# A change to a kernel

A Trainium2 kernel in Tile. Each change is traced through the code before it is run; then its result is given, and at the end why.

## The inputs

The reference program's inputs, by name, type and shape:

~~~text
x: float32 [4, 256, 256]
ctx_1024: float32 [4, 4096, 256]
mask_BxS2_bk0: bool [4, 4096]
L0_xattn_Wq_w: float32 [1024, 256]
L0_xattn_Wq_b: float32 [1024]
L0_xattn_out_w: float32 [256, 1024]
L0_xattn_out_b: float32 [256]
L0_attn_pos: float32 [511, 1, 256]
L0_attn_in_proj_weight: float32 [768, 256]
L0_attn_in_proj_bias: float32 [768]
L0_attn_pos_proj_weight: float32 [256, 256]
L0_attn_pos_proj_bias: float32 [256]
L0_attn_out_proj_weight: float32 [256, 256]
L0_attn_out_proj_bias: float32 [256]
L0_attn_r_w_bias: float32 [16, 16]
L0_attn_r_r_bias: float32 [16, 16]
L0_ffn_g_shared: float32 [256]
L0_ffn_W1_s: float32 [2, 256, 1024]
L0_ffn_b1_s: float32 [2, 1024]
L0_ffn_W2_s: float32 [2, 1024, 256]
L0_ffn_b2_s: float32 [2, 256]
L0_ffn_g_routed: float32 [256]
L0_ffn_W1_r: float32 [8, 256, 1024]
L0_ffn_b1_r: float32 [8, 1024]
L0_ffn_W2_r: float32 [8, 1024, 256]
L0_ffn_b2_r: float32 [8, 256]
L0_ffn_centroids: float32 [256, 8]
L1_xattn_Wq: float32 [256, 256]
L1_xattn_bq: float32 [256]
L1_xattn_Wkv: float32 [256, 512]
L1_xattn_bkv: float32 [512]
L1_xattn_Wo: float32 [256, 256]
L1_xattn_bo: float32 [256]
L1_attn_Wq: float32 [256, 256]
L1_attn_bq: float32 [256]
L1_attn_Wk: float32 [256, 256]
L1_attn_bk: float32 [256]
L1_attn_Wv: float32 [256, 256]
L1_attn_bv: float32 [256]
L1_attn_Wo: float32 [256, 256]
L1_attn_bo: float32 [256]
L1_attn_W1: float32 [256, 1024]
L1_attn_b1: float32 [1024]
L1_attn_W2: float32 [1024, 256]
L1_attn_b2: float32 [256]
L1_attn_g1: float32 [256]
L1_attn_beta1: float32 [256]
L1_attn_g2: float32 [256]
L1_attn_beta2: float32 [256]
L1_ffn_Wq: float32 [256, 256]
L1_ffn_bq: float32 [256]
L1_ffn_Wk: float32 [256, 256]
L1_ffn_bk: float32 [256]
L1_ffn_Wv: float32 [256, 256]
L1_ffn_bv: float32 [256]
L1_ffn_Wo: float32 [256, 256]
L1_ffn_bo: float32 [256]
L1_ffn_g1: float32 [256]
L1_ffn_be1: float32 [256]
L1_ffn_g2: float32 [256]
L1_ffn_be2: float32 [256]
L1_ffn_Wg: float32 [256, 8]
L1_ffn_bg: float32 [8]
L1_ffn_We: float32 [8, 256, 256]
L1_ffn_bexp: float32 [8, 256]
~~~

## The kernel

This version passes the check below. Parts that the changes do not touch are left out, as marked.

~~~python
from contextlib import ExitStack
import numpy as np
import concourse.bacc as bacc
import concourse.bass as bass
import concourse.tile as tile
from concourse import mybir
from concourse.bass_utils import run_bass_kernel_spmd
from concourse.masks import make_identity
F32 = mybir.dt.float32
U8 = mybir.dt.uint8
AF = mybir.ActivationFunctionType
ALU = mybir.AluOpType
AX = mybir.AxisListType
P = 128
B = 4
S = 256
NT = B * S
TT = NT // P
D = 256
DC = D // P
NK = 4096
H = 16
HD = D // H
G = 4
SLAB = 512
NS = NK // SLAB
KC = NK // P
FF = 1024
FC = FF // P
NE = 8
SLOT_TILES = (2 * NT + NE * (P - 1)) // P
EPS = 1e-5
EPS_RMS = float(np.finfo(np.float32).eps)
MASKED = -1e30
UNITS = 4
UNIT_MASK = (HD, 0)
UNIT_MAX = (HD + 1, 1)
VW = HD + 1
# ... lines 39 to 56 left out
COL_AT, N_COLS = _at(COLS)
ROW_AT, N_ROWS = _at(ROWS)
CONST_AT, N_CONSTS = _at(CONSTS)
class Net:
# ... lines 61 to 66 left out
        self.small = pool("small", 2)
        self.act = None
        self.n = 0
        self.turn = 0
        self.ident = self.const.tile([P, P], F32, name="ident")
        make_identity(nc, self.ident)
        self.cols = self.const.tile([P, N_COLS], F32, name="cols")
# ... lines 74 to 76 left out
        self.ones = self.const.tile([1, P], F32, name="ones")
# ... lines 78 to 80 left out
    def block(self, ctx, name, sc=(2, 2), mm=3):
        psum = bass.MemoryType.PSUM
        new = lambda n, bufs, **kw: ctx.enter_context(
            self.tc.tile_pool(name=f"{name}_{n}", bufs=bufs, reuse_waits="tile", **kw)
        )
        self.ps_sc = new("ps_sc", sc[0], space=psum)
        self.sc_banks = sc[1]
        self.ps_mm = new("ps_mm", mm, space=psum)
        self.ps_o = new("ps_o", 1, space=psum)
        self.act = new("sb", 1)
        return self.act
    def col(self, name, i=0):
        at = COL_AT[name].start + i
        return self.cols[:, at : at + 1]
    def row(self, name):
        at = ROW_AT[name]
        n = at.stop - at.start
        return self.load(self.act, name, [1, n], self.a["rows"][:, at])
    def konst(self, name):
        return self.consts[:, CONST_AT[name]]
    def name(self, what):
        self.n += 1
        return f"{what}_{self.n}"
    def mm_tile(self, what="mm"):
        return self.ps_mm.tile([P, 512], F32, tag="mm", name=self.name(what))
    def sc_tile(self, what="sc"):
        return self.ps_sc.tile([P, self.sc_banks, 512], F32, tag="sc", name=self.name(what))
    def load(self, pool, name, shape, src, tag=None, bufs=None):
# ... lines 109 to 111 left out
    def load_w(self, pool, name, tag=None, bufs=None):
        src = self.a[name]
        k, n = src.shape
        return self.load(pool, name, [P, k // P, n], src.rearrange("(k p) n -> p k n", p=P), tag, bufs)
    def evacuate(self, dst, src, bias=None):
        self.turn ^= 1
        if self.turn:
            if bias is None:
                self.nc.vector.tensor_copy(dst, src)
            else:
                self.nc.vector.tensor_scalar(dst, src, bias, None, ALU.add)
        elif bias is None:
            self.nc.scalar.copy(dst, src)
        else:
            self.nc.scalar.activation(dst, src, AF.Identity, bias=bias)
    def contract(self, out, pairs, bias=None):
        nc = self.nc
        if bias is not None:
            pairs = [*pairs, (self.ones[:, : out.shape[0]], bias)]
        for i, (w, m) in enumerate(pairs):
            nc.tensor.matmul(out, w, m, start=i == 0, stop=i == len(pairs) - 1)
    def rsqrt(self, v, eps):
        nc = self.nc
        n = v.shape[1]
        tiles = [self.small.tile([P, n], F32, tag=f"rs{i}", name=self.name(f"rs{i}")) for i in range(4)]
        ve, s, r, t = tiles
# ... lines 138 to 146 left out
    def normed(self, x, out, tiles=range(TT)):
        nc = self.nc
        n = len(tiles)
        stats = self.small.tile([P, n, 6], F32, tag="bn", name=self.name("bn"))
        mv = self.small.tile([P, n, 2], F32, tag="mv", name=self.name("mv"))
        for k, i in enumerate(tiles):
            nc.vector.bn_stats(stats[:, k, :], x[:, i, :])
            nc.vector.bn_aggr(mv[:, k, :], stats[:, k, :])
        rstd = self.rsqrt(mv[:, :, 1], EPS)
        for k, i in enumerate(tiles):
            nc.vector.tensor_scalar(
                out[:, i, :], x[:, i, :], mv[:, k, 0:1], rstd[:, k : k + 1], ALU.subtract, ALU.mult
            )
        return out
    def tokens(self, what, pool=None, bufs=None):
        return (pool or self.act).tile([P, TT, D], F32, tag=what, name=self.name(what), bufs=bufs)
    def transposed(self, src, what, scale=None, shift=None, pool=None):
        nc = self.nc
        out = (pool or self.act).tile([P, DC, NT], F32, tag=what, name=self.name(what))
        for q in range(TT // 4):
            for c in range(DC):
                ps = self.mm_tile("tr")
                for k in range(4):
                    nc.tensor.transpose(
                        ps[:, k * P : (k + 1) * P], src[:, 4 * q + k, c * P : (c + 1) * P], self.ident
                    )
                dst = out[:, c, q * 512 : (q + 1) * 512]
                if scale is None:
                    self.evacuate(dst, ps)
                elif shift is None:
                    nc.vector.tensor_scalar(dst, ps, self.col(scale, c), None, ALU.mult)
                else:
                    nc.vector.tensor_scalar(dst, ps, self.col(scale, c), self.col(shift, c), ALU.mult, ALU.add)
# ... lines 180 to 199 stand in the diff
    def halves(self, dsts, ps, bias, m, scalar_only=False):
        nc = self.nc
        for half, dst in enumerate(dsts):
            b, own = self.col(bias, 2 * m + half), self.col("half", half)
            if half and not scalar_only:
# ... lines 205 to 222 stand in the diff
        out = []
        for half in range(2):
            out.append(pool.tile([P, S // P, P], F32, tag=f"negm{half}", name=self.name("negm")))
            self.nc.gpsimd.memset(out[half], 0.0)
        return out
    def turned(self, ps, src):
        for t in range(S // P):
            self.nc.tensor.transpose(ps[:, t * P : (t + 1) * P], src[:, t, :], self.ident)
        return ps[:, :S]
    def sums(self, pool, acc, o):
        nc = self.nc
        ps = acc[:, S : S + 4 * (S // P)]
        for t in range(S // P):
            nc.tensor.matmul(
                ps[:, 4 * t : 4 * t + 4], o[:, t * P : (t + 1) * P], self.konst("pick"), start=True, stop=True
            )
        rec = pool.tile([P, S // P, 4], F32, tag="rec", name=self.name("rec"), bufs=2)
        nc.vector.reciprocal(rec, ps.rearrange("p (t j) -> p t j", j=4))
        wide = pool.tile([P, S // P, P], F32, tag="wide", name=self.name("wide"), bufs=2)
        nc.gpsimd.tensor_copy(
# ... lines 243 to 321 stand in the diff
        into(first + i, ps[:, :D])
    def l0_xattn(self, x):
        nc, a = self.nc, self.a
        with ExitStack() as ctx:
            pool = self.block(ctx, "x0")
            wq = self.load_w(pool, "x0_wqT")
            xn = self.normed(x, self.tokens("xn"))
            xT = self.transposed(xn, "xT")
            qT = pool.tile([P, 8, NT], F32, name="x0_qT")
            for p in range(8):
                for n in range(2):
                    ps = self.mm_tile("q")
                    cols = slice(n * 512, (n + 1) * 512)
                    self.contract(ps, [(wq[:, k, p * P : (p + 1) * P], xT[:, k, cols]) for k in range(DC)])
                    self.evacuate(qT[:, p, cols], ps, self.col("x0_qb", p))
            wo = self.load_w(pool, "x0_woT")
            x_out = x
            brow = self.load(pool, "x0_qb", [1, 1024], a["x0_qb"])
            ob = self.row("x0_ob")
            for b in range(B):
                prod = self.sc_tile("gram")
                for n in range(4):
                    t = pool.tile([P, 8, D + 1], F32, tag="ctx", name=self.name("ctx"), bufs=3)
# ... lines 345 to 366 left out
                sums = pool.tile([1, 2, 1024], F32, tag="sums", name=self.name("sums"), bufs=2)
# ... lines 368 to 418 left out
    def l0_attn(self, x):
        nc, a = self.nc, self.a
        with ExitStack() as ctx:
# ... lines 422 to 431 left out
            NR = 2 * B - 1
# ... lines 433 to 462 left out
                ps = self.mm_tile("bd")
# ... lines 464 to 515 left out
        mul, add = ALU.mult, ALU.add
        n = [0]
        def new(shape, dtype=F32, into=pool):
            n[0] += 1
            return into.tile(shape, dtype, name=self.name(f"place{n[0]}"))
        by_expert = lambda t: t.unsqueeze(1).to_broadcast([P, TT, NE])
        flat = chosen.rearrange("p t e -> p (t e)")
        ps = self.mm_tile("rank")
        nc.tensor.matmul(ps[:, : TT * NE], self.konst("below"), flat, start=True, stop=True)
        nc.tensor.matmul(ps[:, TT * NE : 2 * TT * NE], self.all_ones, flat, start=True, stop=True)
        sums = ps[:, : 2 * TT * NE].rearrange("p (a t e) -> p a t e", a=2, e=NE)
# ... lines 527 to 532 left out
        step = new([P, NE, NE])
# ... lines 534 to 537 left out
        tiles, base, end = new([P, NE]), new([P, NE]), new([P, NE])
# ... lines 539 to 545 left out
        nc.vector.scalar_tensor_tensor(pos, by_expert(base), float(P), pos, op0=mul, op1=add)
        slots = new([P, 2, TT], mybir.dt.uint32, into=kept)
        shares = new([P, 2, TT], into=kept)
        wide = lambda t: t.unsqueeze(2).to_broadcast([P, TT, NE])
        for side, (shift, pick) in enumerate(((-2.0 * SLOT_TILES * P, ALU.min), (1.0, ALU.max))):
# ... lines 551 to 561 left out
            past, self.konst("tiles").unsqueeze(2).to_broadcast(every), end.unsqueeze(1).to_broadcast(every), ALU.is_ge
# ... lines 563 to 567 left out
            past, expert.unsqueeze(2).to_broadcast(every), self.konst("tiles")[:, :NE].unsqueeze(1).to_broadcast(every),
# ... lines 569 to 571 left out
        where = new([P, SLOT_TILES], mybir.dt.int32, into=kept)
        nc.vector.tensor_copy(where, expert)
        each = [P, SLOT_TILES, FC, NE]
        part = pool.tile(each, F32, tag="h", name=self.name("part"), bufs=2)
        first = self.cols[:, COL_AT["f0_b1"]][:, : NE * FC].rearrange("p (e f) -> p f e", f=FC)
# ... lines 577 to 579 left out
        bias = new([P, SLOT_TILES, FC], into=kept)
        nc.vector.tensor_reduce(bias, part, AX.X, add)
        return slots, shares, where, bias
    def l0_ffn(self, x):
        nc, a = self.nc, self.a
        with ExitStack() as ctx:
# ... lines 586 to 600 left out
            with self.tc.tile_pool(name="f0_shared", bufs=1, reuse_waits="tile") as first:
# ... lines 602 to 621 left out
                total = self.small.tile([P, TT], F32, tag="total", name=self.name("total"))
# ... lines 623 to 645 left out
                    ps = self.mm_tile("gT")
                    nc.tensor.transpose(ps[: NE + 2, :P], gates[:, i, :], self.ident)
                    gT = self.small.tile([NE + 2, P], F32, tag="gT", name=self.name("gT"))
                    nc.scalar.copy(gT, ps[: NE + 2, :P])
                    ps = self.mm_tile("b2")
# ... lines 651 to 680 left out
            tiles = ctx.enter_context(self.tc.tile_pool(name="f0_tiles", bufs=1, reuse_waits="tile"))
# ... lines 682 to 684 left out
                src = tiles.tile([P, D], F32, tag="row", name=self.name("row"), bufs=4)
# ... lines 686 to 719 left out
                ps = self.mm_tile("ro")
# ... lines 721 to 749 left out
    def l1_xattn(self, x):
        nc, a = self.nc, self.a
        UN = B * UNITS
        STEPS = KC // 2
        ALL = UN * STEPS
        AHEAD = STEPS + 2
        HALF = NK // 2
        with ExitStack() as ctx:
# ... lines 758 to 769 left out
            with self.tc.tile_pool(name="x1_in", bufs=1, reuse_waits="tile") as first:
# ... lines 771 to 782 left out
            main = ctx.enter_context(self.tc.tile_pool(name="x1_main", bufs=1, reuse_waits="tile"))
# ... lines 784 to 857 left out
                qm[un] = main.tile([P, S], F32, tag="qm", name=self.name("qm"), bufs=2)
                nc.vector.tensor_add(qm[un], self.turned(self.mm_tile("nm"), negm[u % 2]), q[:, b, u, :])
            def into(i, ps):
                nc.vector.tensor_add(x[:, i, :], ps, x[:, i, :])
# ... lines 862 to 888 left out
                sc_bank, mm_bank = lambda: self.sc_tile()[:, 0, :], lambda: self.mm_tile("mx")
# ... lines 890 to 898 left out
                    probs[j] = main.tile([P, 512], F32, tag="probs", name=self.name("probs"), bufs=8)
# ... lines 900 to 902 left out
                        mx[un2] = main.tile([P, S // P, 4, NS], F32, tag="mx", name=self.name("mx"), bufs=2)
                    nc.vector.tensor_reduce(mx[un2][:, k2 % 2, j, k2 // 2 : k2 // 2 + 1], bd[j], AX.X, ALU.max)
            def weigh(t, probs, acc):
                un, k = divmod(t, STEPS)
                b, u = divmod(un, UNITS)
                for c in range(2):
                    chunk = 2 * k + c
                    for j in range(4):
                        at = (chunk % VC * H + 8 * (u // 2) + 4 * (u % 2) + j) * VW
                        nc.tensor.matmul(
# ... lines 913 to 917 left out
                            tile_position=(0, 32 * j),
                        )
            with self.tc.manual_schedule():
# ... lines 921 to 924 left out
                last = acc = rec = None
                for t in range(-AHEAD, ALL + 2):
                    probs, o = {}, None
                    on, ahead = 0 <= t < ALL, t + AHEAD < ALL
# ... lines 929 to 934 left out
                    if last:
                        if (t - 1) % STEPS == 0:
                            acc = self.ps_o.tile([P, 512], F32, tag="o", name=self.name("acc"))
                        weigh(t - 1, last, acc)
                        if t % STEPS == 0:
                            o = main.tile([P, S], F32, tag="osb", name=self.name("osb"), bufs=2)
                            nc.scalar.copy(o, acc[:, :S])
                    if on and ahead:
                        rows(t, (2, 3), (0, 1), probs)
                    fill(t)
                    un, k = divmod(t + AHEAD, STEPS)
                    if k == STEPS - 1 and un < UN:
                        close_maxima(un)
                    if k == 0 and 0 < un <= UN:
                        turn_maxima(un - 1)
                    if rec is not None:
                        b, u = divmod(rec[0], UNITS)
                        nc.vector.tensor_mul(q[:, b, u, :], rec[1], self.turned(self.mm_tile("rec"), rec[2]))
                        rec = None
                        if u == UNITS - 1:
                            for i in range(S // P):
                                self.project_out(q[:, b], wo, ob, i, into, 2 * b)
                    if o is not None:
# ... lines 958 to 1126 stand in the diff
        net = Net(ctx, tc, a, out)
        x = net.tokens("x", net.res)
        tiled = lambda ap: ap.rearrange("(t p) d -> p t d", p=P)
# ... lines 1130 to 1136 stand in the diff
    return out.reshape(H * 32, w.shape[1])
def _heads_col(b):
    out = np.zeros((H, 32), b.dtype)
    out[:, :HD] = b.reshape(H, HD)
    return out.reshape(G, P).T
def _pairs(w):
    return w.reshape(*w.shape[:-1], -1, 2)[..., ::-1].reshape(w.shape)
def _col(b):
    return b.reshape(-1, P).T
def _constants():
    out = np.zeros((P, N_CONSTS), np.float32)
    at = lambda name: out[:, CONST_AT[name]]
    p = np.arange(P)
    at("pick")[32 * np.arange(4) + HD, np.arange(4)] = 1.0
    at("heads")[p, p // HD] = 1.0
    e = np.arange(NE * NE)
    at("before")[:, e % NE < e // NE] = 1.0
    at("below")[:] = p[:, None] < p[None, :]
    at("bounds")[:] = P * np.arange(NE)
    at("tiles")[:] = np.arange(SLOT_TILES)
    return out
def _turns():
    turns = np.zeros((P, 2, 2, S), np.float32)
# ... lines 1160 to 1163 left out
    for half in range(2):
        for j in range(4):
            for i in range(HD):
                row = 32 * j + HD * half + i
# ... lines 1168 to 1173 left out
def _unit_col(b, one=None):
    out = np.zeros((UNITS, 4, 32), np.float32)
    for u in range(UNITS):
        low = HD * (u % 2)
# ... lines 1178 to 1188 left out
    cols = {
        "x0_qb": _col(i["L0_xattn_Wq_b"]),
        "a0_qb": _col(in_b[:D]), "a0_rr": _col(i["L0_attn_r_r_bias"]), "a0_pb": _col(i["L0_attn_pos_proj_bias"]),
        "f0_gs": _col(i["L0_ffn_g_shared"]), "f0_gr": _col(i["L0_ffn_g_routed"]),
        "f0_b1": _col(np.concatenate([i["L0_ffn_b1_r"], i["L0_ffn_b1_s"]])),
        "half": _halves(), "one": _unit_col(np.zeros(H * HD), UNIT_MAX)[:, :2],
# ... lines 1195 to 1204 left out
    rows = {
        "x0_ob": i["L0_xattn_out_b"], "a0_ob": i["L0_attn_out_proj_bias"],
        "x1_ob": i["L1_xattn_bo"], "a1_ob": i["L1_attn_bo"], "a1_b2": i["L1_attn_b2"],
        "f1_ob": i["L1_ffn_bo"], "f1_bg": i["L1_ffn_bg"],
    }
    row = lambda *parts: np.concatenate([p.reshape(-1) for p in parts])[None, :]
# ... lines 1211 to 1256 left out
~~~

## The check

Each version is built for the chip and then run in the instruction-level simulator with its race detector on. The run must end, and the outputs must be finite and agree with the reference within bounds. A version can fail by a data race, a semaphore race, a deadlock, NaN or inf, wrong values, a read of memory that it has not written, or a refusal by the build. The simulator fills memory that was never written with NaN and refuses most reads of bytes that still belong to an earlier tile. Tile gives a tile its slot at its first write; tiles of one tag take their slots in the order in which the code first writes them, while other ready work may be reordered; a deadlock over slots is found when the kernel is built. The race detector takes semaphore waits and drains, with what follows from them, as order. Queue order serves between TensorE's matmuls and transposes, except in the row-tile case below; on another engine it does not order a compute instruction's write after an earlier compute instruction's read, whatever the distance. It also counts as data races, when nothing orders them, two engines on one PSUM bank and 32-partition quadrant, reads included; two matmuls from different row tiles of one tiling mode into one bank and quadrant; and two Pool instructions in which different Q7 cores both read or both write the same 16 partitions, the cores being counted from each operand's start partition. A wait on an engine's compute instruction covers its earlier compute instructions. Most reads of SBUF or PSUM bytes last written under another tensor's name are refused, padding included.

## Change 1, to the kernel above

~~~diff
--- before.py
+++ after.py
@@ -180,20 +180,21 @@
         return out
     def top2(self, score, logit, pool=None):
         nc = self.nc
-        shape = [P, TT, NE, NE]
+        n = score.shape[1]
+        shape = [P, n, NE, NE]
         pool = pool or self.act
         more, same = (pool.tile(shape, F32, tag=f"top{i}", name=self.name(f"top{i}")) for i in range(2))
         other = lambda t: t.unsqueeze(2).to_broadcast(shape)
         own = lambda t: t.unsqueeze(3).to_broadcast(shape)
         flat = lambda t: t.rearrange("p t e j -> p t (e j)")
-        before = self.konst("before").unsqueeze(1).to_broadcast([P, TT, NE * NE])
+        before = self.konst("before").unsqueeze(1).to_broadcast([P, n, NE * NE])
         nc.vector.tensor_tensor(more, other(logit), own(logit), ALU.is_gt)
         nc.vector.tensor_tensor(same, other(score), own(score), ALU.is_equal)
-        step = pool.tile([P, TT, NE * NE], F32, tag="top2", name=self.name("top2"))
+        step = pool.tile([P, n, NE * NE], F32, tag="top2", name=self.name("top2"))
         nc.vector.tensor_tensor(step, before, flat(more), ALU.subtract)
         nc.vector.tensor_mul(step, step, flat(same))
         nc.vector.tensor_add(step, step, flat(more))
-        rank = self.small.tile([P, TT, NE], F32, tag="rank", name=self.name("rank"))
+        rank = pool.tile([P, n, NE], F32, tag="rank", name=self.name("rank"))
         nc.vector.tensor_reduce(rank, step.rearrange("p t (e j) -> p t e j", j=NE), AX.X, ALU.add)
         nc.vector.tensor_scalar(rank, rank, 2.0, None, ALU.is_lt)
         return rank
@@ -205,18 +206,11 @@
                 nc.vector.tensor_scalar(dst, ps, own, b, ALU.mult, ALU.add)
             else:
                 nc.scalar.activation(dst, ps, AF.Identity, bias=b, scale=own)
-    def project_heads(self, w, x, bias, out):
-        for n in range(x.shape[2] // 512):
-            cols = slice(n * 512, (n + 1) * 512)
-            for m in range(DC):
-                ps = self.mm_tile("ph")
-                self.contract(ps, [(w[:, k, m * P : (m + 1) * P], x[:, k, cols]) for k in range(DC)])
-                self.halves([out[:, 2 * m + h, cols] for h in range(2)], ps, bias, m)
     def output_row(self, w, value_bias, bias):
         ps = self.mm_tile("ob")
         pairs = [(self.col(value_bias, u), w[:, u, :]) for u in range(UNITS)]
-        self.contract(ps[0:1, :D], [*pairs, (self.ones[:, :1], self.row(bias))])
-        row = self.act.tile([1, D], F32, tag="ob", name=self.name("ob"))
+        row = self.row(bias)
+        self.contract(ps[0:1, :D], [*pairs, (self.ones[:, :1], row)])
         self.nc.scalar.copy(row, ps[0:1, :D])
         return row
     def negated_maxima(self, pool):
@@ -243,79 +237,6 @@
             wide.rearrange("p t (j c) -> p t j c", c=32), rec.unsqueeze(3).to_broadcast([P, S // P, 4, 32])
         )
         return wide
-    def self_attention(self, pool, q, k, v, out, project):
-        nc = self.nc
-        UN = B * UNITS
-        negm = self.negated_maxima(pool)
-        qm, probs, accs, os, recs = {}, {}, {}, {}, {}
-        at = lambda un: (un % UNITS, slice(un // UNITS * S, (un // UNITS + 1) * S))
-        def quad(i, low):
-            heads = (0, 1) if low else (2, 3)
-            others = (2, 3) if low else (0, 1)
-            i2 = i + 2
-            sc = {j: self.sc_tile() for j in heads} if 0 <= i < UN else {}
-            bd = {j: self.mm_tile("mx") for j in others} if i2 < UN else {}
-            rows = lambda j: slice(32 * j, 32 * j + 32)
-            for c in range(2):
-                for j in sc:
-                    u, cols = at(i)
-                    key = slice(cols.start + c * P, cols.start + (c + 1) * P)
-                    nc.tensor.matmul(
-                        sc[j][:, 0, c * S : (c + 1) * S], k[rows(j), u, key], qm[i][rows(j), :], start=True, stop=True
-                    )
-                for j in bd:
-                    u, cols = at(i2)
-                    own = slice(cols.start + c * P, cols.start + (c + 1) * P)
-                    nc.tensor.matmul(
-                        bd[j][:, c * S : (c + 1) * S], q[rows(j), u, own], k[rows(j), u, cols], start=True, stop=True
-                    )
-            for j in sc:
-                probs[i, j] = pool.tile([P, 512], F32, tag="probs", name=self.name("probs"), bufs=8)
-                nc.scalar.activation(probs[i, j], sc[j][:, 0, :], AF.Exp, scale=0.25)
-            for j in bd:
-                nc.vector.tensor_reduce(
-                    negm[i2 % 2][:, :, 32 * j + UNIT_MAX[i2 % 2]],
-                    bd[j].rearrange("p (t s) -> p t s", s=S), AX.X, ALU.max, negate=True,
-                )
-        def weigh(i):
-            u, cols = at(i)
-            acc = accs[i] = self.ps_o.tile([P, 512], F32, tag="o", name=self.name("acc"))
-            for c in range(2):
-                for j in range(4):
-                    nc.tensor.matmul(
-                        acc[32 * j : 32 * j + 32, :S],
-                        v[:, cols.start // P + c, 4 * u + j, :],
-                        probs[i, j][:, c * S : (c + 1) * S],
-                        start=c == 0,
-                        stop=c == 1,
-                        tile_position=(0, 32 * j),
-                    )
-            os[i] = pool.tile([P, S], F32, tag="osb", name=self.name("osb"), bufs=3)
-            nc.scalar.copy(os[i], acc[:, :S])
-        with self.tc.manual_schedule():
-            for i in range(-2, UN + 6):
-                quad(i, True)
-                ps = self.ps_o.tile([P, 512], F32, tag="f", name=self.name("nm"))
-                if 0 <= i + 1 < UN:
-                    maxima = self.turned(ps, negm[(i + 1) % 2])
-                if 0 <= i - 3 < UN:
-                    u, cols = at(i - 3)
-                    shares = self.turned(ps[:, S:], recs[i - 3])
-                if 0 <= i + 1 < UN:
-                    u, cols = at(i + 1)
-                    qm[i + 1] = pool.tile([P, S], F32, tag="qm", name=self.name("qm"), bufs=2)
-                    nc.vector.tensor_add(qm[i + 1], maxima, q[:, u, cols])
-                if 0 <= i - 3 < UN:
-                    u, cols = at(i - 3)
-                    nc.vector.tensor_mul(out[:, u, cols], os[i - 3], shares)
-                if 0 <= i - 2 < UN:
-                    recs[i - 2] = self.sums(pool, accs[i - 2], os[i - 2])
-                b, r = divmod(i - 7, UNITS)
-                if 0 <= b < B and r < 2:
-                    project(2 * b + r)
-                quad(i, False)
-                if 0 <= i - 1 < UN:
-                    weigh(i - 1)
     def project_out(self, ctx, w, row, i, into, first=0):
         ps = self.mm_tile("po")
         self.contract(ps[:, :D], [(ctx[:, u, i * P : (i + 1) * P], w[:, u, :]) for u in range(UNITS)], row)
@@ -958,169 +879,352 @@
                         rec = (t // STEPS - 1, o, self.sums(main, acc, o))
                     last = probs
         return x
-    def values_of_tokens(self, pool, w, xT):
-        nc = self.nc
-        v = pool.tile([P, TT, H, 32], F32, tag="sv", name=self.name("sv"))
-        nc.gpsimd.memset(v[:, :, :, HD:], 0.0)
-        nc.gpsimd.memset(v[:, :, :, HD : HD + 1], 1.0)
-        for i in range(TT):
-            ps = self.mm_tile("sv")
-            self.contract(ps[:, :D], [(xT[:, k, i * P : (i + 1) * P], w[:, k, :]) for k in range(DC)])
-            self.evacuate(v[:, i, :, :HD], ps[:, :D].rearrange("p (h d) -> p h d", d=HD))
-        return v
-    def l1_attn(self, x):
+    def l1_self(self, x, out):
         nc, a = self.nc, self.a
+        NB = S // P
         with ExitStack() as ctx:
-            pool = self.block(ctx, "a1", sc=(3, 1))
-            names = ("a1_wq", "a1_wqs", "a1_wk", "a1_wks", "a1_wv", "a1_wo", "a1_W1", "a1_W2")
-            wq, wqs, wk, wks, wv, wo, w1, w2 = (self.load_w(pool, n) for n in names)
+            pool = self.block(ctx, "l1", sc=(3, 1))
+            def tile(tag, shape, bufs):
+                return pool.tile(shape, F32, tag=tag, name=self.name(tag), bufs=bufs)
+            names = ("a1_wq", "a1_wqs", "a1_wk", "a1_wks", "a1_wv")
+            wq1, wqs1, wk1, wks1, wv1 = (self.load_w(pool, n) for n in names)
             turns = self.load(pool, "turns", [P, 2, 2, S], a["turns"].rearrange("p (h t s) -> p h t s", h=2, t=2))
-            ob = self.output_row(wo, "a1_bv", "a1_ob")
-            z = self.normed(x, self.tokens("xn"))
-            zn = self.normed(z, self.tokens("zn", pool))
-            zT = self.transposed(zn, "xT", "a1_g1", "a1_be1")
-            v = self.values_of_tokens(pool, wv, zT)
-            def rotated(w, ws, bias, biass, what, one=None):
-                out = pool.tile([P, UNITS, NT], F32, name=what)
-                for n in range(2):
-                    cols = slice(n * 512, (n + 1) * 512)
-                    for m in range(DC):
-                        parts = []
-                        for weight in (w, ws):
-                            ps = self.mm_tile("ro")
-                            self.contract(
-                                ps, [(weight[:, k, m * P : (m + 1) * P], zT[:, k, cols]) for k in range(DC)]
-                            )
-                            parts.append(ps)
-                        for half in range(2):
-                            u = 2 * m + half
-                            ts = []
-                            for turn, (ps, b) in enumerate(zip(parts, (bias, biass))):
-                                t = pool.tile([P, 2, S], F32, tag=f"ro{turn}", name=self.name("ro"), bufs=2)
-                                nc.vector.scalar_tensor_tensor(
-                                    t,
-                                    ps.rearrange("p (b s) -> p b s", s=S),
-                                    self.col(b, u),
-                                    turns[:, half, turn].unsqueeze(1).to_broadcast([P, 2, S]),
-                                    op0=ALU.add,
-                                    op1=ALU.mult,
-                                )
-                                ts.append(t.rearrange("p b s -> p (b s)"))
-                            if one:
-                                nc.gpsimd.tensor_scalar(ts[1], ts[1], self.col(one, half), None, ALU.add)
-                            nc.gpsimd.tensor_add(out[:, u, cols], *ts)
-                return out
-            q = rotated(wq, wqs, "a1_bq", "a1_bqs", "a1_q")
-            k = rotated(wk, wks, "a1_bk", "a1_bks", "a1_k", "one")
-            att = pool.tile([P, UNITS, NT], F32, name="a1_att")
-            y = self.tokens("y", pool)
-            x_out = x
-            def into(i, ps):
-                nc.vector.tensor_add(y[:, i, :], ps, z[:, i, :])
-                nc.gpsimd.tensor_add(x_out[:, i, :], y[:, i, :], x[:, i, :])
-            self.self_attention(pool, q, k, v, att, lambda i: self.project_out(att, wo, ob, i, into))
-            yn = self.normed(y, self.tokens("zn", pool))
-            yT = self.transposed(yn, "xT", "a1_g2", "a1_be2")
-            b2 = self.row("a1_b2")
-            for n in range(2):
-                cols = slice(n * 512, (n + 1) * 512)
-                h = pool.tile([P, FC, 512], F32, tag="sv", name=self.name("h1"))
-                for f in range(FC):
-                    ps = self.mm_tile("h1")
-                    self.contract(ps, [(w1[:, c, f * P : (f + 1) * P], yT[:, c, cols]) for c in range(DC)])
-                    nc.scalar.activation(h[:, f, :], ps, AF.Relu, bias=self.col("a1_b1", f))
-                for t in range(4):
-                    i = 4 * n + t
-                    ps = self.mm_tile("h2")
-                    self.contract(
-                        ps[:, :D], [(h[:, f, t * P : (t + 1) * P], w2[:, f, :]) for f in range(FC)], b2
-                    )
-                    nc.vector.tensor_add(x_out[:, i, :], ps[:, :D], x_out[:, i, :])
-        return x_out
-    def l1_ffn(self, x):
-        nc, a = self.nc, self.a
-        with ExitStack() as ctx:
-            pool = self.block(ctx, "f1", sc=(3, 1))
-            wq, wk, wv, wo, wg = (self.load_w(pool, n) for n in ("f1_wq", "f1_wk", "f1_wv", "f1_wo", "f1_wg"))
+            wo1, w1, w2 = (self.load_w(pool, n) for n in ("a1_wo", "a1_W1", "a1_W2"))
+            ob1, b2 = self.output_row(wo1, "a1_bv", "a1_ob"), self.row("a1_b2")
+            wq2, wk2, wv2, wo2, wg = (self.load_w(pool, n) for n in ("f1_wq", "f1_wk", "f1_wv", "f1_wo", "f1_wg"))
+            ob2, bg = self.output_row(wo2, "f1_bv", "f1_ob"), self.row("f1_bg")
             we = pool.tile([P, DC, NE, D], F32, name="f1_we")
             for c in range(DC):
                 nc.sync.dma_start(we[:, c], a["f1_we"][:, c * P : (c + 1) * P, :].rearrange("e p n -> p e n"))
             be = self.load(pool, "f1_bexp", [NE, D], a["f1_bexp"])
             affine = pool.tile([P, 4, D], F32, name="f1_affine")
             nc.sync.dma_start(affine.rearrange("p a d -> p (a d)"), a["f1_affine"].partition_broadcast(P))
-            z = self.normed(x, self.tokens("xn"))
-            zT = self.transposed(z, "xT")
-            ob = self.output_row(wo, "f1_bv", "f1_ob")
-            q = pool.tile([P, UNITS, NT], F32, name="f1_q")
-            k = pool.tile([P, UNITS, NT], F32, name="f1_k")
-            self.project_heads(wq, zT, "f1_bq", q)
-            self.project_heads(wk, zT, "f1_bk", k)
-            v = self.values_of_tokens(pool, wv, zT)
-            att = pool.tile([P, UNITS, NT], F32, name="f1_att")
-            o = self.tokens("o", pool)
-            into = lambda i, ps: nc.scalar.copy(o[:, i, :], ps)
-            self.self_attention(pool, q, k, v, att, lambda i: self.project_out(att, wo, ob, i, into))
-            def affine_norm(src, n, residual, out):
-                self.normed(src, src)
-                for i in range(TT):
-                    nc.gpsimd.tensor_mul(src[:, i, :], src[:, i, :], affine[:, n, :])
-                    nc.vector.tensor_add(src[:, i, :], src[:, i, :], affine[:, n + 1, :])
-                    nc.gpsimd.tensor_add(out[:, i, :], src[:, i, :], residual[:, i, :])
-            y = self.tokens("y", pool)
-            affine_norm(o, 0, z, y)
-            yT = self.transposed(y, "xT")
-            prob = pool.tile([P, TT, NE], F32, name="f1_prob")
-            bg = self.row("f1_bg")
-            ps = self.mm_tile("gl")
-            for i in range(TT):
-                self.contract(
-                    ps[:, i * NE : (i + 1) * NE],
-                    [(yT[:, c, i * P : (i + 1) * P], wg[:, c, :]) for c in range(DC)],
-                    bg,
-                )
-            logits = pool.tile([P, TT, NE], F32, name="f1_logits")
-            nc.vector.tensor_copy(logits, ps[:, : TT * NE].rearrange("p (t e) -> p t e", e=NE))
-            m = self.small.tile([P, TT], F32, tag="total", name=self.name("gm"))
-            wide = lambda t: t.unsqueeze(2).to_broadcast([P, TT, NE])
-            nc.vector.tensor_reduce(m, logits, AX.X, ALU.max)
-            nc.vector.tensor_tensor(prob, logits, wide(m), ALU.subtract)
-            nc.scalar.activation(prob, prob, AF.Exp)
-            nc.vector.tensor_reduce(m, prob, AX.X, ALU.add)
-            nc.vector.reciprocal(m, m)
-            nc.vector.tensor_mul(prob, prob, wide(m))
-            gates = self.top2(prob, logits)
-            nc.vector.tensor_mul(gates, gates, prob)
-            moe = self.tokens("o", pool)
-            for i in range(TT):
+            negm = self.negated_maxima(pool)
+            own = lambda b: x[:, NB * b : NB * (b + 1), :]
+            q, k, v, att, zs, ys = {}, {}, {}, {}, {}, {}
+            def inverse_root(var, eps=EPS):
+                shape = [P, var.shape[1]]
+                new = lambda i: pool.tile(shape, F32, tag=f"ir{i}", name=self.name(f"ir{i}"), bufs=3)
+                ve, s, r, t = (new(i) for i in range(4))
+                nc.vector.tensor_scalar(ve, var, eps, None, ALU.add)
+                nc.scalar.activation(s, ve, AF.Ln)
+                nc.scalar.activation(r, s, AF.Exp, scale=-0.5)
+                nc.vector.tensor_mul(t, r, r)
+                nc.vector.tensor_mul(t, t, ve)
+                nc.vector.tensor_scalar(t, t, -0.5, 1.5, ALU.mult, ALU.add)
+                nc.vector.tensor_mul(r, r, t)
+                return r
+            def moments(src):
+                stats = pool.tile([P, NB, 6], F32, tag="st", name=self.name("st"), bufs=3)
+                mv = pool.tile([P, NB, 2], F32, tag="mo", name=self.name("mo"), bufs=3)
+                for t in range(NB):
+                    nc.vector.bn_stats(stats[:, t, :], src[:, t, :])
+                    nc.vector.bn_aggr(mv[:, t, :], stats[:, t, :])
+                return mv, inverse_root(mv[:, :, 1])
+            def apply(src, mv, r, dst):
+                for t in range(NB):
+                    nc.vector.tensor_scalar(
+                        dst[:, t, :], src[:, t, :], mv[:, t, 0:1], r[:, t : t + 1], ALU.subtract, ALU.mult
+                    )
+            def turn(src, scale=None, shift=None):
+                ps = self.mm_tile("tr")
+                for c in range(DC):
+                    for t in range(NB):
+                        at = c * S + t * P
+                        nc.tensor.transpose(ps[:, at : at + P], src[:, t, c * P : (c + 1) * P], self.ident)
+                dst = tile("T", [P, DC, S], 4)
+                if scale is None:
+                    nc.scalar.copy(dst.rearrange("p c s -> p (c s)"), ps)
+                else:
+                    for c in range(DC):
+                        nc.scalar.activation(
+                            dst[:, c, :], ps[:, c * S : (c + 1) * S], AF.Identity,
+                            bias=self.col(shift, c), scale=self.col(scale, c),
+                        )
+                return dst
+            def values(key, w, xT):
+                v[key] = t = tile("v", [P, NB, H, 32], 3)
+                nc.gpsimd.memset(t[:, :, :, HD:], 0.0)
+                nc.gpsimd.memset(t[:, :, :, HD : HD + 1], 1.0)
+                ps = self.mm_tile("v")
+                for i in range(NB):
+                    self.contract(ps[:, i * D : (i + 1) * D], [(xT[:, c, i * P : (i + 1) * P], w[:, c, :]) for c in range(DC)])
+                nc.scalar.copy(t[:, :, :, :HD], ps.rearrange("p (i h d) -> p i h d", i=NB, d=HD))
+            def heads(w, xT, m, ps):
+                self.contract(ps, [(w[:, c, m * P : (m + 1) * P], xT[:, c, :]) for c in range(DC)])
+            def rotated(dst, ws, biases, xT, m, one):
+                ps = self.mm_tile("ro")
+                for i, w in enumerate(ws):
+                    heads(w, xT, m, ps[:, i * S : (i + 1) * S])
+                for half in range(2):
+                    u = 2 * m + half
+                    ts = []
+                    for i, bias in enumerate(biases):
+                        t = tile(f"ro{i}", [P, S], 2)
+                        nc.vector.scalar_tensor_tensor(
+                            t, ps[:, i * S : (i + 1) * S], self.col(bias, u), turns[:, half, i], op0=ALU.add, op1=ALU.mult
+                        )
+                        ts.append(t)
+                    if one:
+                        nc.gpsimd.tensor_scalar(ts[1], ts[1], self.col("one", half), None, ALU.add)
+                    nc.gpsimd.tensor_add(dst[:, u, :], *ts)
+            def projected(key, wo, row):
+                ps = self.mm_tile("po")
+                for t in range(NB):
+                    pairs = [(att[key][:, u, t * P : (t + 1) * P], wo[:, u, :]) for u in range(UNITS)]
+                    self.contract(ps[:, t * D : (t + 1) * D], pairs, row)
+                return ps
+            flat = lambda t: t.rearrange("p t d -> p (t d)")
+            def before_first(b):
+                z = zs[0, b] = tile("z", [P, NB, D], 5)
+                mv, r = moments(own(b))
+                apply(own(b), mv, r, z)
+                vz = pool.tile([P, NB], F32, tag="vz", name=self.name("vz"), bufs=3)
+                nc.vector.tensor_mul(vz, r, r)
+                nc.vector.tensor_mul(vz, vz, mv[:, :, 1])
+                r2 = inverse_root(vz)
+                zn = tile("n", [P, NB, D], 4)
+                for t in range(NB):
+                    nc.scalar.activation(zn[:, t, :], z[:, t, :], AF.Copy, scale=r2[:, t : t + 1])
+                yield 0.0, 9.0
+                zT = turn(zn, "a1_g1", "a1_be1")
+                yield 0.5, 1.5
+                q[0, b], k[0, b] = (tile(n, [P, UNITS, S], 3) for n in "qk")
+                for m in range(DC):
+                    rotated(q[0, b], (wq1, wqs1), ("a1_bq", "a1_bqs"), zT, m, False)
+                    yield 1.8, 0.0
+                    rotated(k[0, b], (wk1, wks1), ("a1_bk", "a1_bks"), zT, m, True)
+                    yield 1.8, 0.0
+                values((0, b), wv1, zT)
+                yield 1.8, 4.0
+            def after_first(b):
+                ps = projected((0, b), wo1, ob1)
+                y = tile("y", [P, NB, D], 2)
+                nc.vector.tensor_add(flat(y), ps, flat(zs.pop((0, b))))
+                nc.gpsimd.tensor_add(flat(own(b)), flat(y), flat(own(b)))
+                mv, r = moments(y)
+                yn = tile("n", [P, NB, D], 4)
+                apply(y, mv, r, yn)
+                yield 4.4, 7.0
+                yT = turn(yn, "a1_g2", "a1_be2")
+                yield 0.5, 1.5
+                h = tile("h", [P, FC, S], 1)
+                for f in range(0, FC, 2):
+                    ps = self.mm_tile("h1")
+                    for i in range(2):
+                        part = ps[:, i * S : (i + 1) * S]
+                        self.contract(part, [(w1[:, c, (f + i) * P : (f + i + 1) * P], yT[:, c, :]) for c in range(DC)])
+                        nc.scalar.activation(h[:, f + i, :], part, AF.Relu, bias=self.col("a1_b1", f + i))
+                    yield 1.8, 0.0 if f + 2 < FC else 1.0
+                ps = self.mm_tile("h2")
+                for t in range(NB):
+                    self.contract(
+                        ps[:, t * D : (t + 1) * D], [(h[:, f, t * P : (t + 1) * P], w2[:, f, :]) for f in range(FC)], b2
+                    )
+                    if t + 1 < NB:
+                        yield 3.9, 0.0
+                nc.vector.tensor_add(flat(own(b)), ps, flat(own(b)))
+                z = zs[1, b] = tile("z", [P, NB, D], 5)
+                mv, r = moments(own(b))
+                apply(own(b), mv, r, z)
+                yield 3.9, 6.0
+                zT = turn(z)
+                yield 0.5, 1.5
+                q[1, b], k[1, b] = (tile(n, [P, UNITS, S], 3) for n in "qk")
+                for w, bias, dst in ((wq2, "f1_bq", q[1, b]), (wk2, "f1_bk", k[1, b])):
+                    ps = self.mm_tile("ph")
+                    for m in range(DC):
+                        heads(w, zT, m, ps[:, m * S : (m + 1) * S])
+                        self.halves([dst[:, 2 * m + i, :] for i in range(2)], ps[:, m * S : (m + 1) * S], bias, m)
+                    yield 1.8, 0.0
+                values((1, b), wv2, zT)
+                yield 1.8, 2.0
+            def after_second(b):
+                ps = projected((1, b), wo2, ob2)
+                o = tile("n", [P, NB, D], 4)
+                nc.scalar.copy(flat(o), ps)
+                both = lambda n: affine[:, n, :].unsqueeze(1).to_broadcast([P, NB, D])
+                def affine_norm(src, n, residual, dst):
+                    mv, r = moments(src)
+                    nc.gpsimd.tensor_tensor(residual, residual, both(n + 1), ALU.add)
+                    apply(src, mv, r, src)
+                    nc.vector.tensor_tensor(src, src, both(n), ALU.mult)
+                    nc.gpsimd.tensor_tensor(dst, src, residual, ALU.add)
+                y = tile("y", [P, NB, D], 2)
+                affine_norm(o, 0, zs.pop((1, b)), y)
+                yield 4.4, 9.0
+                yT = turn(y)
+                nc.gpsimd.tensor_tensor(own(b), own(b), y, ALU.add)
+                yield 0.5, 1.5
+                ps = self.mm_tile("gl")
+                for t in range(NB):
+                    self.contract(
+                        ps[:, t * NE : (t + 1) * NE], [(yT[:, c, t * P : (t + 1) * P], wg[:, c, :]) for c in range(DC)], bg
+                    )
+                small = lambda what, shape: tile(what, shape, 2)
+                logits, prob, m = small("gl", [P, NB, NE]), small("gp", [P, NB, NE]), small("gm", [P, NB])
+                nc.vector.tensor_copy(logits, ps[:, : NB * NE].rearrange("p (t e) -> p t e", e=NE))
+                wide = lambda t: t.unsqueeze(2).to_broadcast([P, NB, NE])
+                nc.vector.tensor_reduce(m, logits, AX.X, ALU.max)
+                nc.vector.tensor_tensor(prob, logits, wide(m), ALU.subtract)
+                nc.scalar.activation(prob, prob, AF.Exp)
+                nc.vector.tensor_reduce(m, prob, AX.X, ALU.add)
+                nc.vector.reciprocal(m, m)
+                nc.vector.tensor_mul(prob, prob, wide(m))
+                gates = small("gg", [P, NB, NE])
+                nc.vector.tensor_mul(gates, self.top2(prob, logits), prob)
+                yield 1.3, 6.0
                 ps = self.mm_tile("gT")
-                nc.tensor.transpose(ps[:NE, :P], gates[:, i, :], self.ident)
-                gT = self.small.tile([NE, P], F32, tag="gT", name=self.name("gT"))
-                nc.scalar.copy(gT, ps[:NE, :P])
+                for t in range(NB):
+                    nc.tensor.transpose(ps[:NE, t * P : (t + 1) * P], gates[:, t, :], self.ident)
+                gT = pool.tile([NE, S], F32, tag="gT2", name=self.name("gT"), bufs=1)
+                nc.scalar.copy(gT, ps[:NE, :S])
+                yield 0.5, 1.0
+                moe, other = (tile(n, [P, NB, D], 2) for n in ("moe", "moe2"))
                 ps = self.mm_tile("be")
-                nc.tensor.matmul(ps[:, :D], gT, be, start=True, stop=True)
-                nc.scalar.copy(moe[:, i, :], ps[:, :D])
-                for e2 in range(NE // 4):
-                    sc = [self.mm_tile("we") for n in range(2)]
-                    for n in range(2):
-                        e = 4 * e2 + 2 * n
+                for t in range(NB):
+                    nc.tensor.matmul(ps[:, t * D : (t + 1) * D], gT[:, t * P : (t + 1) * P], be, start=True, stop=True)
+                nc.scalar.copy(flat(moe), ps)
+                yield 1.0, 0.0
+                for e in range(0, NE, 2):
+                    for t in range(NB):
+                        ps = self.mm_tile("we")
                         self.contract(
-                            sc[n],
+                            ps,
                             [
-                                (yT[:, c, i * P : (i + 1) * P], we[:, c, e : e + 2, :].rearrange("p e n -> p (e n)"))
+                                (yT[:, c, t * P : (t + 1) * P], we[:, c, e : e + 2, :].rearrange("p e n -> p (e n)"))
                                 for c in range(DC)
                             ],
                         )
-                    for n in range(4):
-                        e = 4 * e2 + n
                         nc.vector.scalar_tensor_tensor(
-                            moe[:, i, :], sc[n // 2][:, (n % 2) * D : (n % 2 + 1) * D], gates[:, i, e : e + 1],
-                            moe[:, i, :], op0=ALU.mult, op1=ALU.add,
+                            moe[:, t, :], ps[:, :D], gates[:, t, e : e + 1], moe[:, t, :], op0=ALU.mult, op1=ALU.add
                         )
-                nc.gpsimd.tensor_add(y[:, i, :], y[:, i, :], x[:, i, :])
-            x_out = x
-            affine_norm(moe, 2, y, x_out)
-        return x_out
-BLOCKS = ["l0_xattn", "l0_attn", "l0_ffn", "l1_xattn", "l1_attn", "l1_ffn"]
+                        gate = gates[:, t, e + 1 : e + 2]
+                        if e == 0:
+                            nc.scalar.activation(other[:, t, :], ps[:, D:], AF.Copy, scale=gate)
+                        else:
+                            part = tile("part", [P, D], 2)
+                            nc.scalar.activation(part, ps[:, D:], AF.Copy, scale=gate)
+                            nc.gpsimd.tensor_add(other[:, t, :], other[:, t, :], part)
+                        yield 1.8, 0.0
+                nc.vector.tensor_add(flat(moe), flat(moe), flat(other))
+                affine_norm(moe, 2, own(b), own(b))
+                nc.sync.dma_start(out[:, NB * b : NB * (b + 1), :], own(b))
+                yield 0.0, 0.0
+            now, tasks = [0.0], []
+            def begin(work, key):
+                tasks.append([work, now[0], key])
+            def piece(task):
+                try:
+                    cost, lag = next(task[0])
+                    now[0] += cost
+                    task[1] = now[0] + lag
+                except StopIteration:
+                    tasks.remove(task)
+                    return False
+                return True
+            def between(time):
+                end = now[0] + time
+                while now[0] < end:
+                    ready = [t for t in tasks[:3] if t[1] <= now[0]]
+                    if not ready:
+                        break
+                    piece(ready[0])
+            def through(key):
+                while any(t[2] == key for t in tasks):
+                    at = next(i for i, t in enumerate(tasks) if t[2] == key)
+                    ready = [t for t in tasks[: at + 1] if t[1] <= now[0]]
+                    if ready:
+                        piece(ready[0])
+                    else:
+                        now[0] = min(t[1] for t in tasks[: at + 1])
+            UN = 2 * B * UNITS
+            where = lambda i: ((i // (B * UNITS), i // UNITS % B), i % UNITS)
+            qm, probs, accs, os, recs = {}, {}, {}, {}, {}
+            def quad(i, low):
+                on = (0, 1) if low else (2, 3)
+                others = (2, 3) if low else (0, 1)
+                i2 = i + 2
+                sc = {j: self.sc_tile()[:, 0, :] for j in on} if 0 <= i < UN else {}
+                bd = {j: self.mm_tile("mx") for j in others} if i2 < UN else {}
+                rows = lambda j: slice(32 * j, 32 * j + 32)
+                for c in range(NB):
+                    for j in sc:
+                        key, u = where(i)
+                        nc.tensor.matmul(
+                            sc[j][:, c * S : (c + 1) * S], k[key][rows(j), u, c * P : (c + 1) * P], qm[i][rows(j), :],
+                            start=True, stop=True,
+                        )
+                    for j in bd:
+                        key, u = where(i2)
+                        nc.tensor.matmul(
+                            bd[j][:, c * S : (c + 1) * S], q[key][rows(j), u, c * P : (c + 1) * P], k[key][rows(j), u, :],
+                            start=True, stop=True,
+                        )
+                for j in sc:
+                    probs[i, j] = tile("probs", [P, 512], 8)
+                    nc.scalar.activation(probs[i, j], sc[j], AF.Exp, scale=0.25)
+                for j in bd:
+                    nc.vector.tensor_reduce(
+                        negm[i2 % 2][:, :, 32 * j + UNIT_MAX[i2 % 2]],
+                        bd[j].rearrange("p (t s) -> p t s", s=S), AX.X, ALU.max, negate=True,
+                    )
+                now[0] += 1.07
+            def weigh(i):
+                key, u = where(i)
+                acc = accs[i] = self.ps_o.tile([P, 512], F32, tag="o", name=self.name("acc"))
+                for c in range(NB):
+                    for j in range(4):
+                        nc.tensor.matmul(
+                            acc[32 * j : 32 * j + 32, :S],
+                            v[key][:, c, 4 * u + j, :],
+                            probs.pop((i, j)) [:, c * S : (c + 1) * S] if c == NB - 1 else probs[i, j][:, c * S : (c + 1) * S],
+                            start=c == 0,
+                            stop=c == NB - 1,
+                            tile_position=(0, 32 * j),
+                        )
+                os[i] = tile("osb", [P, S], 3)
+                nc.scalar.copy(os[i], acc[:, :S])
+                now[0] += 1.0
+            with self.tc.manual_schedule():
+                for b in range(B):
+                    begin(before_first(b), ("first", b))
+                through(("first", 0))
+                for i in range(-2, UN + 4):
+                    if i + 2 < UN:
+                        (side, b), u = where(i + 2)
+                        if u == 0:
+                            through(("first", b) if side == 0 else ("mid", b))
+                    quad(i, True)
+                    ps = self.ps_o.tile([P, 512], F32, tag="f", name=self.name("nm"))
+                    if 0 <= i + 1 < UN:
+                        maxima = self.turned(ps, negm[(i + 1) % 2])
+                    if 0 <= i - 3 < UN:
+                        shares = self.turned(ps[:, S:], recs.pop(i - 3))
+                    if 0 <= i + 1 < UN:
+                        key, u = where(i + 1)
+                        qm[i + 1] = tile("qm", [P, S], 2)
+                        nc.vector.tensor_add(qm[i + 1], maxima, q[key][:, u, :])
+                    if 0 <= i - 3 < UN:
+                        key, u = where(i - 3)
+                        if u == 0:
+                            att[key] = tile("att", [P, UNITS, S], 2)
+                        nc.vector.tensor_mul(att[key][:, u, :], os.pop(i - 3), shares)
+                    if 0 <= i - 2 < UN:
+                        recs[i - 2] = self.sums(pool, accs.pop(i - 2), os[i - 2])
+                    now[0] += 1.0
+                    if 0 <= i - 3 < UN:
+                        (side, b), u = where(i - 3)
+                        if u == UNITS - 1:
+                            begin(after_first(b) if side == 0 else after_second(b), ("mid" if side == 0 else "last", b))
+                            tasks[-1][1] += 1.0
+                    between(7.0)
+                    quad(i, False)
+                    if 0 <= i - 1 < UN:
+                        weigh(i - 1)
+                while tasks:
+                    through(tasks[0][2])
+BLOCKS = ["l0_xattn", "l0_attn", "l0_ffn", "l1_xattn"]
 def build(tc, a, out):
     nc = tc.nc
     with ExitStack() as ctx:
@@ -1130,7 +1234,7 @@
         nc.sync.dma_start(x, tiled(a["x"]))
         for block in BLOCKS:
             x = getattr(net, block)(x)
-        nc.sync.dma_start(tiled(out), x)
+        net.l1_self(x, tiled(out))
 def _heads_rows(w):
     out = np.zeros((H, 32, w.shape[1]), w.dtype)
     out[:, :HD] = w.reshape(H, HD, w.shape[1])
~~~

### Trace

1. Diff in order.
 - `top2`: `n = score.shape[1]` replaces TT, and `rank` moves from `self.small` to `pool`.
 - `project_heads`, `self_attention`, `values_of_tokens`, `l1_attn` and `l1_ffn` go.
 - `output_row` reuses its loaded row as destination.
 - `l1_self` is new. PSUM: sc 3, mm 3, tags "o" and "f". SBUF tags: z 5, n 4, T 4, q/k/v 3, att 2, y 2, h 1, ro0/ro1 2, probs 8, osb 3, qm 2, moe/moe2 2.
 - `build` calls `l1_self`, which stores each batch itself.

2. `output_row`: the DMA writes `row`, the ones-matmul reads it, then `scalar.copy(row, ps[0:1, :D])` overwrites it. The copy reads the PSUM bank which that matmul closes, so the overwrite follows the read.

3. `top2`: with NB=2, `step` is [P,2,64] and `rank` [P,2,8], consistent with `logits` and `prob`. `rank` is consumed in the same piece by `tensor_mul(gates, ...)`. The l0_ffn call is left out, so its pool argument cannot be checked.

4. PSUM: 3 + 3 + 1 + 1 = 8 banks. Groups sharing a bank (`projected`, `h2`, `heads`, `gl`) close one before the next opens; a later start clears bits, not data. In `quad`, each row tile j has its own tile. In `weigh` the four j are column tiles in separate quadrants. GpSimd gets no PSUM operand; VectorE takes one at most. The vector and scalar reads of one `we` bank belong to one tile, which Tile orders.

5. Attention tags, step i.
 - `qm[i+1]` needs qm[i-1], last read by quad(i-1,False): earlier.
 - `os[i-1]` needs os[i-4], read at step i-1.
 - acc(i-1) needs `sums` of acc(i-2), issued above it in step i.
 - `wide` for i-2 replaces i-4, turned at step i-1.
 - probs: units i-1 and i hold 8.
 - `negm[i%2]` is rewritten by quad(i), for unit i+2, after its turn at step i-1.

6. q/k/v have 3 slots, yet `tasks[:3]` lets block 3 start early. Can block 3 need block 0's slot too soon? Run the clock.
 - `through(("first",0))` ends at 24.
 - i=-2 runs the three first pieces (ready again at 35.07). i=1 runs three turns.
 - i=2, `through(("first",1))`: now 52.06; `between` then runs four rotated pieces of block 2.
 - i=3: block 2's values, then block 3's q m0, k m0, q m1.

7. At i=3, q[0,0] was last read by `qm[3]` at i=2: free. k[0,0] is still needed by quad(3,False), written after `between`. So GpSimd's `tensor_add(dst[:, u, :], *ts)` for k[0,3] waits for later PE matmuls. Does PE reach them?
 - Vector finishes k m0 (its ro slots were freed by q m0's adds), releasing that bank.
 - q m1's first vector op waits for a ro slot, so one mm bank stays held.
 - quad(3,False) takes 2 sc slots, freed by Exps already issued, and 2 mm banks: 1 + 2 = 3.
 - Those matmuls read qm[3], q[0,1] and k[0,1], all produced earlier. They run, k[0,0] is released, GpSimd continues. No cycle, with no bank to spare.

8. At i=4 `values` of block 3 memsets v[0,3], needing v[0,0], last read by weigh(3) after `between`. The ScalarE copy waits behind it, holding one mm bank. Only block 3 remains in `tasks`, so no further piece follows. quad(4,False) takes the other two mm banks and two sc banks, freed by quad(4,True)'s Exps ahead of the copy. weigh(3) needs probs of unit 3 (issued at i=3) and acc 2's release (sums at i=4, before `between`). It runs, and the cycle does not form.

9. Side 1. after_first(0) begins at i=6: projection at i=7, turn at 9, h1 at 10, h2 at 11, q/k/v at 13. q[1,0] needs block 1, whose k ends at i=7 and v at 8. The cadence repeats every four steps, so q[1,3] comes near i=25, while k[1,0] ends at 19 and v[1,0] at 20. No wait on later code.

10. att: index 2 first written at i=11 needs the projection of index 0 (i=7); index 3 at i=15 needs index 1's projection (i=12). Index 6 at i=27 needs after_second(0), begun at i=22. Its projection is ready by 23, and only after_first(3) is ahead of it in the list.

11. Others.
 - h: block 1's h1 comes at i=14, block 0's h2 at 11.
 - z: at most four z tiles of side 0 and 1 are live at a time; five slots hold.
 - The `h2` bank may be held over a yield; held 1 plus bd 2 is 3, and only one after_first is in h2 at once.
 - gg, moe and moe2 span an after_second of about 22 units against 28 per four steps; the earliest task has priority, so two overlap at most.
 - T: one per task, four slots.

12. Values. z = normed(x); its variance is r²·var, so `inverse_root(vz)` gives the second norm. Ln, Exp(-0.5) and one Newton step suit the loose ScalarE tables: the Trainium skill's activation page bounds exp by hundreds of ULP, which Newton removes. `own(b)` gains y, then the feed-forward, matching the old `x_out`. In after_second, z + affine[1] and own + y + affine[3] reproduce the old residual sums. `other[:, t, :]` is written at e=0 before its adds.

13. Legality. `AF.Copy` with a [P,1] scale is new: the Trainium skill's ScalarE page allows per-partition scale pointers for ACTIVATE, and no printed line refuses Copy.

14. Space, KiB per partition: weights 44, we 16, be + affine 5, rows about 3, turns counted with weights, negm 2, z 10, n 8, T 8, q+k 24, v 12, ro 4, att 8, y 4, h 8, moe pair 8, part 2, probs 16, osb 3, qm 2, wide 2, top tags 1.5, gT2 1, tiny tags about 1: near 193. x adds 8, constants and `small` a few, against about 208. Parts of lines 61 to 80 and the column count are left out, so the exact total cannot be formed; in bytes the printed part is about 193 × 1024 + 8192 = 205,800 of about 212,800, leaving some 7 KB for the rest.

15. Weighing. No data race is found. The riskiest accesses are the early writes of k[0,3] and v[0,3], closed by quad(3,False) and weigh(3) reaching PE with exactly three mm banks. Next come SBUF space and the Copy scale. The forecast is a pass; if it fails, a slot deadlock or a build refusal is likeliest.

Verdict before the run: it passes the check (chance of passing: 70 in 100).

### Result

The version passed the check. It also gave the right result on a Trainium2 chip.

## Why change 1 passed

A near version deadlocked:

~~~text
DeadlockException: Deadlock detected!
Tile ob_4196_16822 (needed by I-16823, InstTensorCopy from kernel.py::214) is waiting for a slot of tag 'ob' of pool 'l1_sb' (bufs=1); all of that tag's slots are held by ob_4187_16800.
Tile k_4404_17467 (needed by I-17493, InstTensorTensor from kernel.py::970) is waiting for a slot of tag 'k' of pool 'l1_sb' (bufs=3); all of that tag's slots are held by k_4217_16885, k_4327_17226, k_4361_17330.
Tile ro0_4416_17505 (needed by I-17506, InstTensorScalarPtr from kernel.py::964) is waiting for a slot of tag 'ro0' of pool 'l1_sb' (bufs=2); all of that tag's slots are held by ro0_4411_17488, ro0_4413_17494.
[cut]
~~~

From that version to this one:

~~~diff
--- before.py
+++ after.py
@@ -210,6 +210,6 @@
         ps = self.mm_tile("ob")
         pairs = [(self.col(value_bias, u), w[:, u, :]) for u in range(UNITS)]
-        self.contract(ps[0:1, :D], [*pairs, (self.ones[:, :1], self.row(bias))])
-        row = self.act.tile([1, D], F32, tag="ob", name=self.name("ob"))
+        row = self.row(bias)
+        self.contract(ps[0:1, :D], [*pairs, (self.ones[:, :1], row)])
         self.nc.scalar.copy(row, ps[0:1, :D])
         return row
~~~

The weak place is `output_row`, now called twice in one block: `ob1, b2 = self.output_row(wo1, ...)`, then `ob2, bg = self.output_row(wo2, ...)`. `ob1` stays live until the last `projected((0, b), wo1, ob1)`, far into the loop. `row = self.row(bias)` makes the row loaded under `a1_ob` or `f1_ob` the result, so the copy asks for no further slot.

The near version wrote each result to a tile of tag `"ob"`. The message states the deciding rule: that tag has `bufs=1`. The second tile's copy, I-16823, waited for the slot held by the first, whose readers come much later.

How that stopped them is likely, as the message is cut and names no PSUM tag. The uncopied `ps = self.mm_tile("ob")` kept one of three mm banks. With another held by a stalled `rotated`, the two `bd` banks of `quad` could not be had, so the k slot of block 0 was never released. The k and ro0 waits printed fit this.

In the kernel before change 1 `l1_attn` and `l1_ffn` each called `output_row` once, in a block of its own, so one slot was enough.

The trace in hindsight. The forecast rests mainly on steps 6 to 8, whose clock and slot counts hold on recount: 24, 35.07, 52.06, block 2's values and three pieces of block 3 at i=3, and 1 + 2 = 3 mm banks.

Step 2 settles only the order of the copy after the matmul. It never asks how many slots two live results need, which is what the near version died of; step 15 therefore ranks other accesses as riskiest. Step 7's "no bank to spare" is the count that the old `"ob"` tile probably broke.

Step 2 also leans on the left-out lines of `load` for the row's slot, step 3 on the unseen `l0_ffn` call, and step 14 on an unseen part of the space total. The result settles the space doubt, the `AF.Copy` scale and the early k and v writes.

To carry over. When separate blocks are merged so that a helper runs twice in one pool, compare the number of its results alive together with the slots of its tag, and count any PSUM bank that a blocked copy would keep.
